# A change to a kernel

A Trainium2 kernel in Tile. Each change is traced through the code before it is run; then its result is given, and at the end why.

## The inputs

From the reference program:

~~~python
kernel_name = 'mk_conv_preact_d2_conv_nchw384_d61436'
def setup_inputs(seed: int = 0):
    np.random.seed(seed)
    _w = jnp.asarray
    def _rec_inputs():
        import jax
        import jax.numpy as jnp
        _gk = jax.random.key(seed)
        x = -0.0003483 + 1 * jax.random.normal(jax.random.fold_in(_gk, 1), (1, 384, 192, 192), jnp.float32)
        return x
    x = _rec_inputs()
    def _L0_conv_setup():
        import jax, jax.numpy as jnp
        import numpy as np
        from jax import lax
        DIM = 384
        HEADS = 8
        DS = 2
        def _topk_softmax(attn, kk):
            idx = lax.top_k(attn, kk)[1]
            mask = jax.nn.one_hot(idx, attn.shape[-1], dtype=attn.dtype).sum(-2)
            return jax.nn.softmax(jnp.where(mask > 0, attn, -jnp.inf), axis=-1)
        key = jax.random.key(seed)
        ks = jax.random.split(key, 6)
        d = DIM
        x = jax.random.normal(ks[0], (1, d, 192, 192), jnp.float32)
        w_qkv = jax.random.normal(ks[1], (3 * d, d), jnp.float32) * 0.02
        b_qkv = jnp.zeros((3 * d,), jnp.float32)
        w_dw = jax.random.normal(ks[2], (3 * d, 1, 3, 3), jnp.float32) * 0.1
        b_dw = jnp.zeros((3 * d,), jnp.float32)
        w_proj = jax.random.normal(ks[3], (d, d), jnp.float32) * 0.02
        b_proj = jnp.zeros((d,), jnp.float32)
        temperature = jnp.ones((HEADS, 1, 1), jnp.float32)
        a1 = jnp.array([0.2], jnp.float32)
        a2 = jnp.array([0.2], jnp.float32)
        a3 = jnp.array([0.2], jnp.float32)
        a4 = jnp.array([0.2], jnp.float32)
        return {'x': x, 'w_qkv': w_qkv, 'b_qkv': b_qkv, 'w_dw': w_dw, 'b_dw': b_dw, 'w_proj': w_proj, 'b_proj': b_proj, 'temperature': temperature, 'a1': a1, 'a2': a2, 'a3': a3, 'a4': a4}
    _L0_conv_all = _L0_conv_setup()
    _L0_conv_in = {k: v for k, v in _L0_conv_all.items() if k in ('w_qkv', 'b_qkv', 'w_dw', 'b_dw', 'w_proj', 'b_proj', 'temperature', 'a1', 'a2', 'a3', 'a4', )}
    del _L0_conv_all
    def _L1_conv_setup():
        import jax, jax.numpy as jnp
        import numpy as np
        STRIDE = 1
        PAD = 3
        def _dwconv(x, w, stride, pad):
            C = x.shape[1]
            return jax.lax.conv_general_dilated(x, w, window_strides=(stride, stride), padding=[(pad, pad), (pad, pad)], dimension_numbers=('NCHW', 'OIHW', 'NCHW'), feature_group_count=C)
        key = jax.random.key(seed)
        k1, k2 = jax.random.split(key)
        x = jax.random.normal(k1, (16, 384, 64, 64), dtype=jnp.float32)
        k_sz = 7
        fan_out = 1 * k_sz * k_sz
        std = np.sqrt(2.0 / fan_out).astype(np.float32)
        weight = jax.random.normal(k2, (384, 1, k_sz, k_sz), dtype=jnp.float32) * std
        return {'x': x, 'weight': weight}
    _L1_conv_all = _L1_conv_setup()
    _L1_conv_in = {k: v for k, v in _L1_conv_all.items() if k in ('weight', )}
    del _L1_conv_all
    return {
        "x": x,
        "L0_conv_w_qkv": _L0_conv_in["w_qkv"],
        "L0_conv_b_qkv": _L0_conv_in["b_qkv"],
        "L0_conv_w_dw": _L0_conv_in["w_dw"],
        "L0_conv_b_dw": _L0_conv_in["b_dw"],
        "L0_conv_w_proj": _L0_conv_in["w_proj"],
        "L0_conv_b_proj": _L0_conv_in["b_proj"],
        "L0_conv_temperature": _L0_conv_in["temperature"],
        "L0_conv_a1": _L0_conv_in["a1"],
        "L0_conv_a2": _L0_conv_in["a2"],
        "L0_conv_a3": _L0_conv_in["a3"],
        "L0_conv_a4": _L0_conv_in["a4"],
        "L1_conv_weight": _L1_conv_in["weight"],
    }
~~~

## The kernel

This version passes the check below. Parts that the changes do not touch are left out, as marked.

~~~python
from contextlib import ExitStack
import concourse.bass as bass
import concourse.tile as tile
from concourse import mybir
from concourse.masks import make_identity
from concourse._compat import with_exitstack
F32 = mybir.dt.float32
AF = mybir.ActivationFunctionType
ALU = mybir.AluOpType
AX = mybir.AxisListType
P = 128
C = 384
KT = C // P
O3 = 3 * C
CT = O3 // P
HW = 192
PS = HW // 2
HEADS = 8
HC = C // HEADS
# ... lines 20 to 22 left out
PR = 4
NB = PS // PR
IR = 2 * PR
BLK = IR * HW
PB = PR * PS
SUB = BLK // 512
NX = 3
# ... lines 30 to 41 left out
    for ct in range(KT)
# ... lines 43 to 50 left out
TR = 32
NT = HW // TR
CP = 4
NJ = HW // CP
# ... lines 55 to 61 left out
ONE = TOP + HALO * NQ
# ... lines 63 to 66 left out
RB = 2
NBC = TR // RB
PBC = NT * PS
UT = 2
FIRST = NBC - 3
# ... lines 72 to 90 left out
):
    nc = tc.nc
    PSUM = bass.MemoryType.PSUM
    xv = x.rearrange("(t p) n -> p t n", p=P)
    const = ctx.enter_context(tc.tile_pool(name="const", bufs=1))
# ... lines 96 to 110 left out
    for kt in range(KT):
# ... lines 112 to 127 left out
    wq = const.tile([P, KT, O3], F32, name="wq")
    wp = const.tile([P, KT, C], F32, name="wp")
    bq = const.tile([P, CT], F32, name="bq")
    wd = const.tile([P, CT, 9], F32, name="wd")
# ... lines 132 to 158 left out
        ps = pool.tile([P, KT, n], F32, name=name)
# ... lines 160 to 172 left out
        for kt in range(KT):
# ... lines 174 to 181 left out
    def norm_of(ps, mid, mean, rstd, name):
# ... lines 183 to 186 left out
        last = nc.gpsimd.tensor_tensor(rstd, rstd, halfneg, ALU.pow).ins
        nc.vector.tensor_tensor(mean, mid, g[:, :, 0], ALU.add)
        return last
    def along_free(dst, src, pool, name, tag=None, pin=lambda ins: ins):
        ps = pool.tile([P, C], F32, name=f"af_{name}", tag=tag or f"af_{name}")
        for t in range(KT):
            dg = const.tile([P, P], F32, name=f"dg_{name}_{t}", tag="dg", bufs=KT)
            nc.vector.tensor_scalar_mul(dg, ident, src[:, t : t + 1])
            pin(nc.tensor.matmul(ps[:, t * P : (t + 1) * P], ones, dg, start=True, stop=True))
        nc.vector.tensor_copy(dst, ps)
    ssq = const.tile([P, 2 * KT, NB], F32, name="ssq")
# ... lines 198 to 200 left out
    rowp = bctx.enter_context(tc.tile_pool(name="rowp", bufs=1))
    ROW = (NT + 2) * (PS + 2)
    def row_tiles(pool, name, n):
        t = pool.tile([P, n * KT * ROW], F32, name=name)
        rows = [
            t[:, k * ROW : (k + 1) * ROW].rearrange("p (t c) -> p t c", c=PS + 2)
# ... lines 207 to 209 left out
    vrows, rowbuf = row_tiles(rowp, "rows", 3)
    xctx = ExitStack()
    xpool = xctx.enter_context(tc.tile_pool(name="xpool", bufs=NX))
    parkp = xctx.enter_context(tc.tile_pool(name="parkp", bufs=1))
    def load_x(b, name):
        xb = xpool.tile([P, KT, BLK], F32, name=f"{name}{b}", tag="xb")
        nc.sync.dma_start(xb, xv[:, :, b * BLK : (b + 1) * BLK])
        return xb
    z = parkp.tile([P, RUN + 4 * P], F32, name="z")
    nc.vector.memset(z[:, 0:RUN], 1.0)
    nc.vector.memset(z[:, RUN:], 0.0)
# ... lines 221 to 229 stand in the diff
    begun_qk = begun_qk[4:] + begun_qk[:4]
    spots = [rowbuf[:, k * 512 : (k + 1) * 512] for k in range(3 * KT * ROW // 512)]
    more = parkp.tile([P, len(begun_qk) - 4 - len(spots), 512], F32, name="more")
    spots += [more[:, k] for k in range(more.shape[1])]
    sums_qk = {}
    mean0 = const.tile([P, KT], F32, name="mean0")
    rstd0 = const.tile([P, KT], F32, name="rstd0")
    chmean = const.tile([P, KT], F32, name="chmean")
    TWO = KT - 1
    OVER = TWO * P // GC * GC + GC - TWO * P
    keep = tc.keep_in_program_order
    with tc.tile_pool(name="stp", bufs=1) as stp, tc.tile_pool(name="xsp", bufs=5) as xsp:
        st = stp.tile([P, KT, NB * SUB, 6], F32, name="st0")
        EP = P // OVER
        EN = HW * HW // EP
# ... lines 245 to 247 left out
        nc.sync.dma_start(xe, bass.AP(x.tensor, x.offset + TWO * P * HW * HW, [[EN, P], [1, EN]]))
# ... lines 249 to 253 left out
        nc.gpsimd.affine_select(
            out=of, in_=of, compare_op=ALU.is_ge, fill=0.0, base=-(P + OVER - GC),
# ... lines 256 to 259 left out
        nc.gpsimd.memset(whole[:, 0:OVER], 0.0)
        none = stp.tile([P, CT], F32, name="none")
        nc.gpsimd.memset(none, 0.0)
        def summed(kt, b, n, t):
# ... lines 264 to 270 stand in the diff
                        ps[:, 0:n], lhs, rhs, start=(i == 0), stop=(i == len(terms) - 1)
                    )
                )
            return ps[:, 0:n]
        def sel(kt, jt):
            return gsel[:, kt, jt * P : (jt + 1) * P]
        def aggregate(kt, lo, hi, name):
            mv = stp.tile([P, 2], F32, name=f"mv0_{kt}_{name}")
            nc.vector.bn_aggr(mv, st[:, kt, lo * SUB : hi * SUB, :].rearrange("p n s -> p (n s)"))
            return mv
        def moments(mv, mid, name):
            d = stp.tile([P, 2], F32, name=f"ds0_{name}")
            nc.vector.tensor_tensor(d[:, 0:1], mv[:, 0:1], mid, ALU.subtract)
            nc.vector.tensor_tensor(d[:, 1:2], d[:, 0:1], d[:, 0:1], ALU.mult)
            nc.vector.tensor_tensor(d[:, 1:2], d[:, 1:2], mv[:, 1:2], ALU.add)
            return d
        def both(kt, most, mid):
            last = moments(aggregate(kt, 0, NX, "last"), mid, f"{kt}_last")
            nc.vector.scalar_tensor_tensor(most, last, NX / NB, most, ALU.mult, ALU.add)
            return most
        def normed(kt, ps, mid):
            g = stp.tile([P, 2], F32, name=f"norm0_{kt}")
            rstd = rstd0[:, kt : kt + 1]
            nc.vector.tensor_scalar_mul(g, ps, 1.0 / GC)
            nc.vector.tensor_tensor(rstd, g[:, 0:1], g[:, 0:1], ALU.mult)
            last = nc.vector.scalar_tensor_tensor(
                rstd, g[:, 1:2], GN_EPS, rstd, ALU.add, ALU.subtract
            ).ins
            power = nc.gpsimd.tensor_tensor(rstd, rstd, halfneg[:, 0:1], ALU.pow).ins
            nc.vector.tensor_tensor(mean0[:, kt : kt + 1], mid, g[:, 0:1], ALU.add)
# ... lines 301 to 306 left out
        for b in reversed(range(NB)):
# ... lines 308 to 323 left out
            if b < NX:
                xb = held[b][:, 0:TWO]
            else:
                xb = xsp.tile([P, TWO, BLK], F32, name=f"xs{b}", tag="xs")
            nc.sync.dma_start(xb, xv[:, 0:TWO, b * BLK : (b + 1) * BLK])
            for kt in range(TWO):
                summed(kt, b, 1, xb[:, kt])
            if b == NB - 1:
# ... lines 332 to 340 left out
        for kt in range(TWO):
            normed(kt, total(f"gs0_{kt}", 2, terms[kt]), mids[:, kt : kt + 1])
        for kt in range(TWO):
            nc.vector.tensor_tensor(
                chmean[:, kt : kt + 1], ds[kt][:, 0:1], mids[:, kt : kt + 1], ALU.add
            )
        for lo, hi in ((0, 2 * C), (2 * C, O3)):
            for kt in range(TWO):
# ... lines 349 to 355 stand in the diff
                    nc.tensor.matmul(
                        ps, wq[:, kt, ct * P : (ct + 1) * P], rows[:, kt, :, g * 64 : (g + 1) * 64],
                        start=(kt == 0), stop=(kt == TWO - 1), skip_group_check=True,
                    )
                )
            if i < len(spots):
                nc.scalar.copy(spots[i], ps)
# ... lines 363 to 367 left out
        kt = TWO
        mid = mids[:, kt : kt + 1]
        for b in [*range(NB - 2, NX, -2), NX, *reversed(range(NX))]:
            n = 2 if b > NX else 1
            if b == NX - 1:
                most = aggregate(kt, NX, NB, "most")
# ... lines 374 to 382 left out
            if b < NX:
                xb = held[b][:, kt]
            else:
                xb = xsp.tile([P, TWO, BLK], F32, name=f"xt{b}", tag="xs")
                xb = xb.rearrange("p k n -> p (k n)")[:, 0 : n * BLK]
            loaded = nc.sync.dma_start(xb, xv[:, kt, b * BLK : (b + n) * BLK]).ins
            summed(kt, b, n, xb)
        d = both(kt, dm, mid)
# ... lines 391 to 397 stand in the diff
                    bias_ps[:, ct : ct + 1], wq[:, kt, ct * P : (ct + 1) * P],
                    mean0[:, kt : kt + 1], start=False, stop=(ct == CT - 1 and kt == KT - 1),
                    skip_group_check=True,
                )
            )
        keep(
            nc.tensor.matmul(
                bias_ps[:, 0:CT], ident, none, start=True, stop=False, skip_group_check=True
            )
        )
        for ct in range(2 * KT):
            for kt in range(TWO):
                leave(ct, kt)
    for i in range(3):
        w = wq[:, TWO, i * C : (i + 1) * C]
        nc.scalar.mul(w, w, rstd0[:, TWO : TWO + 1])
    with tc.issue_after(loaded):
# ... lines 415 to 422 left out
    with tc.issue_after(settled):
        nc.vector.tensor_reduce(sumd, wd, AX.X, ALU.add)
    negb = const.tile([P, CT], F32, name="negb")
    bdb = const.tile([P, CT], F32, name="bdb")
    def fill(dst, ct, *shape):
# ... lines 428 to 430 left out
        src = ones[:, 0:n]
        if len(shape) == 2:
            src = src.rearrange("p (a b) -> p a b", b=shape[1])
        nc.scalar.mul(dst, src, negb[:, ct : ct + 1])
    def row_borders(tiles):
        for ct, t in enumerate(tiles):
            fill(t[:, :, 0 : PS + 2 : PS + 1], 2 * KT + ct, NT + 2, 2)
            fill(t[:, 0, :], 2 * KT + ct, PS + 2)
            fill(t[:, NT + 1, :], 2 * KT + ct, PS + 2)
    order = [(FIRST + i) % NBC for i in range(NBC)]
# ... lines 441 to 443 left out
    def image_rows(ct, b, t0, nt):
        return bass.AP(
            x.tensor,
            x.offset + (ct * P * HW + t0 * TR + b * RB) * HW,
            [[HW * HW, P], [TR * HW, nt], [1, RB * HW]],
        )
    def convolve(i, t0, ct, xb, pin):
        b, rows = order[i], place(i)
        o = (2 * KT + ct) * P
        ps = pv.tile([P, UT, 512], F32, name=f"pv{b}_{t0}_{ct}", tag="pv")
        for u in range(UT):
            for kt in range(KT):
                pin(
                    nc.tensor.matmul(
                        ps[:, u, 0 : RB * HW], wq[:, kt, o : o + P], xb[:, u, kt, :],
                        start=(kt == 0), stop=(kt == KT - 1),
                    )
                )
        pin(
            nc.vector.tensor_reduce(
                rows[ct][:, 1 + t0 : 1 + t0 + UT, 1 : PS + 1],
                ps[:, :, 0 : RB * HW].rearrange("p u (a w b) -> p u w a b", a=2, b=2),
                AX.XY,
                ALU.max,
            )
        )
    with ExitStack() as bx:
        padp = bx.enter_context(tc.tile_pool(name="padp", bufs=1))
        qkp = bx.enter_context(tc.tile_pool(name="qkp", bufs=5))
        trp = bx.enter_context(tc.tile_pool(name="trp", bufs=1))
# ... lines 474 to 514 stand in the diff
            for i0 in range(0, TR + 2 * HALO, GR)
        ]
        with tc.issue_after(loaded):
            for kt in range(KT):
                cs = slice(kt * P, (kt + 1) * P)
                for f in (ONE, BOT + HALO * NQ):
                    nc.sync.dma_start(
                        wh[f - TOP : f - TOP + 2, cs].rearrange("f c n -> c f n"),
                        z[:, RUN : RUN + 2 * P].rearrange("p (f n) -> p f n", f=2),
                    )
                    for k in range(2):
                        one = f + k == ONE
# ... lines 527 to 535 stand in the diff
            while ins.ins.engine == mybir.EngineType.PE and between and next(between[0], between) is between:
                between.pop(0)
            return ins
        def pooled(b, ct, xb, taps):
            rows = xb.rearrange("p t (r c) -> p t r c", c=HW)
            t = ring[ct]
            r0 = 1 + b % 3 * PR
            for g in range(3):
# ... lines 544 to 550 stand in the diff
                    ins = nc.tensor.matmul(
                        ps,
                        wq[:, kt, ct * P : (ct + 1) * P],
                        rows[:, kt, :, g * 64 : (g + 1) * 64],
                        start=(kt == 0),
                        stop=(kt == KT - 1),
                        skip_group_check=begun is not None,
                    )
                    if b > 1:
                        pinned(ins)
                ins = nc.vector.tensor_reduce(
                    t[:, r0 : r0 + PR, 1 + g * 32 : 1 + (g + 1) * 32],
                    ps.rearrange("p (h a w b) -> p h w a b", h=PR, a=2, b=2),
                    AX.XY,
                    ALU.max,
                )
                if b > 1:
                    pinned(ins)
                some(taps, 2)
        def biases():
            for ct in range(CT):
                for kt in range(TWO if ct < 2 * KT else 0, KT):
                    leave(ct, kt)
            nc.vector.tensor_tensor(negb, bias_ps[:, 0:CT], bq, ALU.subtract)
            nc.vector.tensor_tensor(bdb, sumd, negb, ALU.mult)
            nc.vector.tensor_tensor(bdb, bd, bdb, ALU.subtract)
            for ct in range(2 * KT):
                fill(ring[ct][:, :, 0 : PS + 2 : PS + 1], ct, 3 * PR + 2, 2)
                fill(ring[ct][:, 0, :], ct, PS + 2)
        def bordered(b, ct):
            t = ring[ct]
            row = slice(1, PS + 1)
            if b % 3 == 0 and b > 0:
                nc.scalar.copy(t[:, 3 * PR + 1, row], t[:, 1, row])
            if b == NB - 1:
                fill(t[:, 3 * PR + 1, :], ct, PS + 2)
            elif b % 3 == 2:
# ... lines 588 to 595 stand in the diff
                w = wd[:, ct, tap : tap + 1]
                if tap == 0:
                    pin(
                        nc.vector.tensor_scalar(
                            acc, src, w, bdb[:, ct : ct + 1], ALU.mult, ALU.add
                        )
                    )
                else:
                    into = dst if tap == 8 else acc
                    pin(nc.vector.scalar_tensor_tensor(into, src, w, acc, ALU.mult, ALU.add))
                yield
        def some(taps, n):
            for _ in range(n):
# ... lines 609 to 628 stand in the diff
                for lo in range(0, C, PAIR):
                    multiplied = keep(
                        nc.tensor.matmul(
                            grams[0:PAIR, lo : lo + PAIR],
                            sides[0][:, j, lo : lo + PAIR],
                            sides[1][:, j, lo : lo + PAIR],
                            start=False,
                            stop=(b == NB - 1 and j == PB // P - 1),
                            skip_group_check=True,
                        )
                    ).ins
                    yield
        nc.tensor.matmul(
# ... lines 642 to 672 stand in the diff
            nc.vector.tensor_reduce(rn, ssq, AX.X, ALU.add)
            nc.gpsimd.tensor_tensor(rn, rn, halfpos, ALU.pow)
            nc.vector.tensor_scalar_max(rn, rn, 1e-12)
            nc.vector.reciprocal(rn, rn)
            tps = ptr.tile([P, C], F32, name="tps", tag="tr")
            for t in range(KT):
                keep(
                    nc.tensor.matmul(
                        tps[:, t : t + 1], hsel[:, t * P : (t + 1) * P], tmpr, start=True,
                        stop=True,
                    )
# ... lines 684 to 748 stand in the diff
        lower = ap.tile([P, HH, HH], F32, name="lower")
        nc.gpsimd.memset(lower, 1.0)
        nc.gpsimd.affine_select(
            out=lower, in_=lower, compare_op=ALU.is_gt, fill=0.0, base=0,
            pattern=[[1, HH], [-1, HH]], channel_multiplier=0,
        )
        scaled = ap.tile([P, C], F32, name="scaled")
        nc.vector.tensor_tensor(scaled[0:PAIR], grams[0:PAIR], rkb[0:PAIR], ALU.mult)
        att = ap.tile([P, KT, HC], F32, name="att")
        for i, (mt, r0, r1, h) in enumerate(PIECES):
            eng = (nc.gpsimd, nc.scalar)[i % 2]
            o = mt * P - h // 2 * PAIR
            eng.dma_start(att[r0:r1, mt, :], scaled[o + r0 : o + r1, h * HC : (h + 1) * HC])
        scores = nc.vector.tensor_tensor(
            att, att, rn[:, 0:KT].unsqueeze(2).to_broadcast([P, KT, HC]), ALU.mult
        )
        yield
        rank = ap.tile([P, KT, HC], F32, name="rank")
        after = ap.tile([P, HH], F32, name="after")
        with tc.issue_after(scores.ins):
            nc.vector.tensor_reduce(after, lower.rearrange("p d e -> p e d"), AX.X, ALU.add)
        firsts = ap.tile([P, KT, HH], F32, name="firsts")
        seconds = ap.tile([P, KT, HH], F32, name="seconds")
        before, behind = [ap.tile([P, KT, HC], F32, name=n) for n in ("before", "behind")]
        for mt in range(KT):
            full = [P, HH, HH]
            sq = ap.tile(full, F32, name=f"sq{mt}", tag="sq")
            nc.vector.tensor_tensor(
                sq,
                att[:, mt, 0:HH].unsqueeze(1).to_broadcast(full),
# ... lines 779 to 839 left out
        for i, (mt, r0, r1, h) in enumerate(PIECES):
# ... lines 841 to 845 left out
            ps = ptr.tile([P, C], F32, name=f"aT{dt}", tag="tr")
# ... lines 847 to 864 left out
    for tiles in vrows[3:]:
        row_borders(tiles)
    def load_v(i, t0):
        xb = xvs[:, t0 : t0 + UT]
        for kt in range(KT):
            nc.sync.dma_start(xb[:, :, kt], image_rows(kt, order[i], t0, UT))
        return xb
    vbs, begun = {}, set()
    def depthwise_v(i, ct, dys, pin=lambda ins: ins):
        b = order[i % NBC]
        if (i, ct) not in vbs:
# ... lines 876 to 879 left out
        dst = vbs[i, ct]
        for dy in dys:
            r = b + dy - 1
            t0 = 1 + r // NBC
            rows = place(i + dy - 1)[ct]
            for j in range(3):
                src = rows[:, t0 : t0 + NT, j : j + PS]
# ... lines 887 to 896 left out
    AHEAD = 3
    with tc.tile_pool(name="ap", bufs=1) as ap:
# ... lines 899 to 905 left out
        for t0 in range(0, NT, UT):
            xb = load_v(i, t0)
# ... lines 908 to 911 left out
        for ct in range(KT):
            depthwise_v(1, ct, (0, 1))
        advance(99)
        xb = load_v(AHEAD, 0)
        for ct in range(KT):
            depthwise_v(AHEAD - 2, ct, (2,), keep)
            convolve(AHEAD, 0, ct, xb, keep)
        for _ in chain:
# ... lines 920 to 935 left out
    junk = wq[:, 0:2, 0 : RB * NT * NJ].rearrange("p k (n j) -> p k n j", j=NJ)
# ... lines 937 to 943 left out
                ps = ptr.tile([P, C], F32, name=f"po{b}_{ct}_{h}", tag="tr")
# ... lines 945 to 958 left out
    def project(i, ot, gl, pin=lambda ins: ins):
# ... lines 960 to 962 left out
        for h in range(2):
            ps = ptr.tile([P, C], F32, name=f"pr{b}_{ot}_{h}", tag="tr")
# ... lines 965 to 973 left out
            pin(
                nc.scalar.activation(
                    yh[:, h], ps[:, 0:H], AF.Identity, bias=bpm[:, ot : ot + 1],
                    accum_out=ysum[:, ot, b, h : h + 1],
# ... lines 978 to 986 left out
    def residual(i, ot, y, xr, pin):
        b = order[i % NBC]
        flat = sxs[(i * KT + ot) % len(sxs)]
        xq = xr.rearrange("p t (a j e) -> p a t j e", a=RB, e=CP)
# ... lines 991 to 1049 left out
    for i in range(AHEAD, NBC):
        j = i - 2
        for ct in range(KT if i > AHEAD else 0):
            if ct == 0:
                xb = load_v(i, 0)
# ... lines 1055 to 1057 left out
        xb = load_v(i, UT)
        for ct in range(KT):
# ... lines 1060 to 1067 left out
        xb = load_v(i, 2 * UT)
# ... lines 1069 to 1075 left out
        for _ in sums[2]:
# ... lines 1077 to 1079 left out
        for ct in range(KT):
            depthwise_v(j, ct, dys[1:] if (j, ct) == (NBC - 1, 0) else dys, keep)
    before = [()] * KT
    for j in range(NBC - 2, NBC + 1):
        gl = attend(j, keep)
        after = []
# ... lines 1086 to 1095 left out
        before = after
    for ot in range(KT):
        for _ in before[ot]:
# ... lines 1099 to 1101 left out
    with ExitStack() as ex_:
# ... lines 1103 to 1106 left out
        wide = ex_.enter_context(tc.tile_pool(name="wide", bufs=1))
        data = [P, CB, NT, JP]
# ... lines 1109 to 1112 left out
        outp = ex_.enter_context(tc.tile_pool(name="outp", bufs=2))
# ... lines 1114 to 1160 left out
        part = wide.tile([P, 4], F32, name="part")
        for k, (base, q) in enumerate(((TOP, 0), (BOT, 0), (TOP, NQ - HALO), (BOT, NQ - HALO))):
# ... lines 1163 to 1185 left out
        with tc.tile_pool(name="gps1", bufs=1, space=PSUM) as gps:
# ... lines 1187 to 1207 left out
        pc = ex_.enter_context(tc.tile_pool(name="pc", bufs=4, space=PSUM))
# ... lines 1209 to 1247 left out
        for kt in range(1, KT):
            nc.vector.tensor_scalar_mul(offs[:, kt, :], ones, off1[:, kt : kt + 1])
        nc.sync.dma_start(wh[ONE - TOP].rearrange("(t p) n -> p t n", p=P), offs)
        def borders(n):
            main, aux = mains[n]
            cs = span(n)
            def border(t, lo, hi, j, k, nj):
                part = t[lo:hi, :, :, j : j + nj]
# ... lines 1256 to 1297 left out
        def spread(n, apart, res=None, qs=range(CP), copies=None):
# ... lines 1299 to 1315 left out
        last = None
        later = {2 * kt: kt for kt in range(1, KT)}
        for n in range(steps):
# ... lines 1319 to 1326 left out
            apart = outp.tile([P, CP, 2, NT * NJ], F32, name=f"apart{n}", tag="apart", bufs=3)
            ahead = {}
# ... lines 1329 to 1413 left out
    arrays, args = {}, []
# ... lines 1415 to 1427 left out
~~~

## The check

Each version is built for the chip and then run in the instruction-level simulator with its race detector on. The run must end, and the outputs must be finite and agree with the reference within bounds. A version can fail by a data race, a semaphore race, a deadlock, NaN or inf, wrong values, a read of memory that it has not written, or a refusal by the build. The simulator fills memory that was never written with NaN and refuses most reads of bytes that still belong to an earlier tile. Tile gives a tile its slot at its first write; tiles of one tag take their slots in the order in which the code first writes them, while other ready work may be reordered; a deadlock over slots is found when the kernel is built.

## Change 1, to the kernel above

~~~diff
--- before.py
+++ after.py
@@ -221,9 +221,18 @@
     psx = ExitStack()
     pgram = psx.enter_context(tc.tile_pool(name="pgram", bufs=1, space=PSUM))
     grams = pgram.tile([P, C], F32, name="grams")
-    ptr = psx.enter_context(tc.tile_pool(name="ptr", bufs=3, space=PSUM))
     qx = ExitStack()
-    pq = qx.enter_context(tc.tile_pool(name="pq", bufs=4, space=PSUM))
+    pb = qx.enter_context(tc.tile_pool(name="pb", bufs=1, space=PSUM))
+    bank_da = pb.tile([P, 3, 512], F32, name="bank_da")
+    bank_bc = pb.tile([P, 3, 512], F32, name="bank_bc")
+    bank_r = pb.tile([P, 512], F32, name="bank_r")
+    def turns_of(banks):
+        k = -1
+        while True:
+            k += 1
+            yield banks[k % len(banks)]
+    small = turns_of([bank_da[:, 1], bank_da[:, 2], bank_r])
+    large = turns_of([bank_bc[:, 0], bank_bc[:, 1], bank_bc[:, 2], bank_da[:, 0]])
     held = {b: xpool.tile([P, KT, BLK], F32, name=f"xs{b}", tag="xb") for b in range(NX)}
     begun_qk = [(0, ct, g) for ct in range(2 * KT) for g in range(3)]
     begun_qk += [(1, ct, g) for ct in range(2) for g in range(3)]
@@ -264,7 +273,7 @@
             for j in range(n * SUB):
                 nc.vector.bn_stats(st[:, kt, b * SUB + j, :], t[:, j * 512 : (j + 1) * 512])
         def total(name, n, terms):
-            ps = ptr.tile([P, C], F32, name=name, tag="tr")
+            ps = next(small)
             for i, (lhs, rhs) in enumerate(terms):
                 keep(
                     nc.tensor.matmul(
@@ -349,7 +358,7 @@
                 nc.scalar.mul(wq[:, kt, lo:hi], wq[:, kt, lo:hi], rstd0[:, kt : kt + 1])
         def begin(i):
             b, ct, g = begun_qk[i]
-            ps = pq.tile([P, 512], F32, name=f"pq{b}_{ct}_{g}_begun", tag="pq")
+            ps = next(large)
             rows = held[b].rearrange("p t (r c) -> p t r c", c=HW)
             for kt in range(TWO):
                 keep(
@@ -391,7 +400,7 @@
         ps = total("gs0_2", 2, [(sel(1, 2), ds[1]), (shared[:, P:], de), (whole, d)])
         stats0, settled = normed(kt, ps, mid)
         nc.vector.tensor_tensor(chmean[:, kt : kt + 1], d[:, 0:1], mid, ALU.add)
-        bias_ps = ptr.tile([P, C], F32, name="bias_ps", tag="tr")
+        bias_ps = next(small)
         def leave(ct, kt):
             keep(
                 nc.tensor.matmul(
@@ -474,41 +483,42 @@
         gwp = bx.enter_context(tc.tile_pool(name="gwp", bufs=1))
         def weights(kt, i0, i1):
             g = gwp.tile([P, GR, GQ, TR], F32, name=f"g{kt}_{i0}", tag="g")
-            nc.gpsimd.memset(g, 0.0)
+            keep(nc.gpsimd.memset(g, 0.0))
             for kr in range(KS):
                 lo, hi = max(i0, kr), min(i1, kr + TR)
                 if lo < hi:
-                    nc.gpsimd.tensor_copy(
+                    keep(nc.gpsimd.tensor_copy(
                         bass.AP(
                             g.tensor,
                             g.offset + ((lo - i0) * GQ + CP - 1) * TR + lo - kr,
                             [g.ap[0], [TR, KS], [GQ * TR + 1, hi - lo]],
                         ),
                         w7s[:, kt, kr, :].unsqueeze(2).to_broadcast([P, KS, hi - lo]),
-                    )
+                    ))
+            yield
             lo, hi = max(i0, HALO), min(i1, HALO + TR)
             cs = slice(kt * P, (kt + 1) * P)
             for v in range(CP if lo < hi else 0):
-                nc.gpsimd.dma_start(
+                keep(nc.gpsimd.dma_start(
                     wt[v * TR + lo - HALO : v * TR + hi - HALO, cs].rearrange("f c n -> c f n"),
                     bass.AP(
                         g.tensor,
                         g.offset + ((lo - i0) * GQ + v) * TR,
                         [g.ap[0], [GQ * TR, hi - lo], [1, 2 * P]],
                     ),
-                )
+                ))
             for i in range(i0, i1):
                 if HALO <= i < HALO + TR:
                     continue
                 f = i * NQ if i < HALO else BOT - TOP + (i - HALO - TR) * NQ
-                nc.gpsimd.dma_start(
+                keep(nc.gpsimd.dma_start(
                     wh[f : f + NQ, cs].rearrange("f c n -> c f n"),
                     bass.AP(
                         g.tensor,
                         g.offset + (i - i0) * GQ * TR,
                         [g.ap[0], [TR, NQ], [1, P]],
                     ),
-                )
+                ))
         pieces = [
             (kt, i0, min(i0 + GR, TR + 2 * HALO))
             for kt in range(KT)
@@ -527,9 +537,10 @@
                         nc.sync.dma_start(
                             sh[f + k - TOP, cs], z[:, 0:RUN] if one else z[:, RUN : 2 * RUN]
                         )
-        ring = []
-        for ct in range(2 * KT):
-            ring.append(padp.tile([P, 3 * PR + 2, PS + 2], F32, name=f"ring{ct}"))
+        rings = [
+            padp.tile([P, 2, 3 * PR + 2, PS + 2], F32, name=f"ring{pair}") for pair in range(KT)
+        ]
+        ring = [rings[ct // 2][:, 1 - ct % 2] for ct in range(2 * KT)]
         between = []
         def pinned(ins):
             keep(ins)
@@ -544,7 +555,7 @@
                 begun, there = sums_qk.pop((b, ct, g), (None, False))
                 ps = begun
                 if not there:
-                    ps = pq.tile([P, 512], F32, name=f"pq{b}_{ct}_{g}", tag="pq")
+                    ps = next(large)
                     if begun is not None:
                         nc.scalar.copy(ps, begun)
                 for kt in range(KT) if begun is None else (TWO,):
@@ -588,8 +599,7 @@
                 nc.scalar.copy(t[:, 0, row], t[:, 3 * PR, row])
         def depthwise(b, ct, dst, pin):
             r0 = b % 3 * PR
-            acc = ptr.tile([P, C], F32, name=f"acc{b}_{ct}", tag="tr")
-            acc = acc.rearrange("p (r c) -> p r c", c=PS)
+            acc = sum_bank(b)[:, 0:C].rearrange("p (r c) -> p r c", c=PS)
             for tap in range(9):
                 i, j = divmod(tap, 3)
                 src = ring[ct][:, r0 + i : r0 + i + PR, j : j + PS]
@@ -609,20 +619,22 @@
                 next(taps, None)
         Q = 32
         def squares(b, ct, t):
-            junk = ptr.tile([P, C], F32, name=f"junk{b}_{ct}", tag="tr")
-            nc.scalar.activation(junk, t, AF.Square, accum_out=ssq[:, ct, b : b + 1])
+            keep(nc.scalar.activation(t, t, AF.Square, accum_out=ssq[:, ct, b : b + 1]))
         def turned(side, turns):
             for a in range(P // Q):
                 for f in range(P // Q):
-                    nc.scalar.copy(
-                        side[f * Q : (f + 1) * Q].rearrange("p c (t n) -> p t c n", n=P)[
-                            :, :, :, a * Q : (a + 1) * Q
-                        ],
-                        turns[a * Q : (a + 1) * Q].rearrange("p t (c n) -> p t c n", n=P)[
-                            :, :, :, f * Q : (f + 1) * Q
-                        ],
-                    )
-                yield
+                    copy = nc.gpsimd.tensor_copy if a == f else nc.scalar.copy
+                    keep(
+                        copy(
+                            side[f * Q : (f + 1) * Q].rearrange("p c (t n) -> p t c n", n=P)[
+                                :, :, :, a * Q : (a + 1) * Q
+                            ],
+                            turns[a * Q : (a + 1) * Q].rearrange("p t (c n) -> p t c n", n=P)[
+                                :, :, :, f * Q : (f + 1) * Q
+                            ],
+                        )
+                    )
+                    yield
         def products(b, sides):
             nonlocal multiplied
             for j in range(PB // P):
@@ -642,31 +654,88 @@
             grams, z[:, RUN : RUN + P], z[:, RUN : RUN + grams.shape[1]], start=True, stop=False,
             skip_group_check=True,
         )
-        copies, sides = iter(()), []
-        turns = multiplied = None
+        multiplied = sum_pool = None
+        turning = {}
+        sides = {}
+        def sum_bank(b):
+            if sum_pool is not None:
+                return sum_pool.tile([P, C], F32, name=f"acc{b}", tag="tr")
+            return next(small) if b == 0 else bank_r
         def pe_keep(ins):
             return keep(ins) if ins.ins.engine == mybir.EngineType.PE else ins
-        def finish(b, ct, dst, taps, now=False):
-            nonlocal copies, turns
+        waiting = []
+        def fill_in(n):
+            while n > 0 and waiting:
+                if next(waiting[0], waiting) is waiting:
+                    waiting.pop(0)
+                else:
+                    n -= 1
+        def squared(b, ct, flat):
+            squares(b, ct, flat)
+            yield
+        def sided(b, s, turns):
+            side = trp.tile(
+                [P, PB // P, C], F32, name=f"qkT{b}_{s}", tag=f"qkT{s}", bufs=2 - s
+            )
+            sides.setdefault(b, []).append(side)
+            yield from turned(side, turns)
+        def transposed(b, ct, dst):
+            s, t = divmod(ct, KT)
+            if (b, s) not in turning:
+                turning[b, s] = [
+                    trp.tile([P, KT, PB], F32, name=f"turns{b}_{s}", tag=f"turns{s}"), 0
+                ]
+            flat = dst.rearrange("p h w -> p (h w)")
+            ins = nc.vector.transpose(turning[b, s][0][:, t], flat)
+            if b > 0:
+                keep(ins)
+            waiting.insert(0, squared(b, ct, flat))
+            turning[b, s][1] += 1
+            if turning[b, s][1] == KT:
+                waiting.append(sided(b, s, turning.pop((b, s))[0]))
+        MOVED = (0, KT)
+        def summed_up():
+            for b in range(1, NB):
+                for ct in range(2 * KT):
+                    if ct in MOVED:
+                        continue
+                    dst = qkp.tile([P, PR, PS], F32, name=f"qk{b}_{ct}", tag="qk")
+                    for k, _ in enumerate(depthwise(b, ct, dst, keep)):
+                        if k == 8:
+                            transposed(b, ct, dst)
+                        yield
+        ready = []
+        def moved():
+            k = 0
+            for b in range(1, NB):
+                for ct in MOVED:
+                    r0 = b % 3 * PR
+                    dst = qkp.tile([P, PR, PS], F32, name=f"qk{b}_{ct}", tag="qk")
+                    flat = dst.rearrange("p h w -> p (h w)")
+                    for tap in range(9):
+                        i, j = divmod(tap, 3)
+                        src = ring[ct][:, r0 + i : r0 + i + PR, j : j + PS]
+                        w = wd[:, ct, tap : tap + 1]
+                        if tap == 0:
+                            keep(
+                                nc.scalar.activation(
+                                    dst, src, AF.Identity, bias=bdb[:, ct : ct + 1], scale=w
+                                )
+                            )
+                        else:
+                            part = parts[k % len(parts)]
+                            k += 1
+                            keep(
+                                nc.scalar.mul(part.rearrange("p (h w) -> p h w", w=PS), src, w)
+                            )
+                            keep(nc.gpsimd.tensor_tensor(flat, flat, part, ALU.add))
+                        if tap == 8:
+                            ready.append((b, ct, dst))
+                        yield
+        def finish(b, ct, dst, taps):
             some(taps, 9)
-            s, t = divmod(ct, KT)
-            if t == 0:
-                turns = trp.tile([P, KT, PB], F32, name=f"turns{b}_{s}", tag=f"turns{s}")
-            flat = dst.rearrange("p h w -> p (h w)")
-            ins = nc.vector.transpose(turns[:, t], flat)
-            if b > 0:
-                pinned(ins)
-            for _ in copies:
-                pass
-            squares(b, ct, flat)
-            if t == KT - 1:
-                side = trp.tile(
-                    [P, PB // P, C], F32, name=f"qkT{b}_{s}", tag=f"qkT{s}", bufs=2 - s
-                )
-                sides.append(side)
-                copies = turned(side, turns)
-                for _ in range(4 if now else 2):
-                    next(copies)
+            transposed(b, ct, dst)
+            fill_in(99)
         rn = const.tile([P, 2 * KT], F32, name="rn")
         rkb = const.tile([P, C], F32, name="rkb")
         def norms():
@@ -684,65 +753,254 @@
                 )
             nc.vector.tensor_tensor(rn[:, 0:KT], rn[:, 0:KT], tps[:, 0:KT], ALU.mult)
             along_free(rkb, rn[:, KT : 2 * KT], ptr, "rk", "tr", keep)
+        def weights_of(b):
+            return weights(*pieces[b]) if b < len(pieces) else iter(())
         last = None
-        for b in range(NB + 1):
-            xb, xvb = None, []
-            if b < NB:
-                xb = held.pop(b) if b in held else load_x(b, "xq")
-            else:
-                qx.close()
-                pv = psx.enter_context(tc.tile_pool(name="pv", bufs=2, space=PSUM))
-                for n in range(3):
-                    t = xpool.tile([P, 2, UT, KT, RB * HW], F32, name=f"xv_begun{n}", tag="xb")
-                    for k in range(2):
-                        i, t0 = divmod((2 * n + k) * UT, NT)
-                        for kt in range(KT):
-                            nc.sync.dma_start(t[:, k, :, kt], image_rows(kt, order[i], t0, UT))
-                        xvb += [(i, t0, ct, t[:, k]) for ct in range(KT)]
+        for b in range(2):
+            xb = held.pop(b)
             for ct in range(2 * KT):
                 dst, taps = None, iter(())
                 if b > 0:
                     dst = qkp.tile([P, PR, PS], F32, name=f"qk{b}_{ct}", tag="qk")
-                    taps = depthwise(b - 1, ct, dst, pinned if b > 1 else lambda ins: ins)
-                if b < NB:
-                    if ct == KT + 1 and b > 1:
-                        done, sides = sides[0:2], sides[2:]
-                        between.append(products(b - 2, done))
-                    if b == 0 and ct < 2:
-                        if ct == 0:
-                            pooled(b, 0, xb, taps)
-                            pooled(b, 1, xb, taps)
-                            biases()
-                    else:
-                        pooled(b, ct, xb, taps)
-                    bordered(b, ct)
+                    taps = depthwise(b - 1, ct, dst, lambda ins: ins)
+                if b == 0 and ct < 2:
+                    if ct == 0:
+                        pooled(b, 0, xb, taps)
+                        pooled(b, 1, xb, taps)
+                        biases()
+                else:
+                    pooled(b, ct, xb, taps)
+                bordered(b, ct)
                 if last is not None:
                     finish(*last)
                     last = None
                 if b > 0:
                     last = b - 1, ct, dst, taps
-                if b == NB:
-                    if ct == KT - 1:
-                        between.append(products(b - 2, sides[0:2]))
-                    some(taps, 4)
-                    convolve(*xvb.pop(0), pinned)
-                    some(taps, 5)
-                    convolve(*xvb.pop(0), pinned)
-            if b == NB:
-                finish(*last, True)
-                for _ in range(2):
-                    convolve(*xvb.pop(0), pinned)
-                norms()
-                for _ in products(b - 1, sides[2:4]):
+            if b == 0:
+                with tc.issue_after(stats0):
+                    for _ in weights_of(b):
+                        pass
+        finish(*last)
+        flat = more.rearrange("p k n -> p (k n)")
+        HN = PB
+        parts = [flat[:, k * HN : (k + 1) * HN] for k in range(4)]
+        combos = flat[:, 4 * HN : 4 * HN + KT * 5 * P].rearrange(
+            "p (o k n) -> p o k n", k=5, n=P
+        )
+        mixes = [
+            rowbuf[:, k * 4 * HN : (k + 1) * 4 * HN].rearrange("p (k n) -> p k n", n=HN)
+            for k in range(3)
+        ]
+        shared5 = [rowbuf[:, (12 + k) * HN : (13 + k) * HN] for k in range(2)]
+        added = [
+            rowbuf[:, (14 + 2 * k) * HN : (16 + 2 * k) * HN].rearrange("p (k n) -> p k n", n=HN)
+            for k in range(2)
+        ]
+        ratio = const.tile([P, 2], F32, name="ratio")
+        keep(nc.vector.reciprocal(ratio, rstd0[:, 0:2]))
+        keep(nc.vector.tensor_tensor(ratio[:, 0:1], ratio[:, 0:1], rstd0[:, 1:2], ALU.mult))
+        keep(nc.vector.tensor_tensor(ratio[:, 1:2], ratio[:, 1:2], rstd0[:, 0:1], ALU.mult))
+        def wq_of(kt, ct):
+            return wq[:, kt, ct * P : (ct + 1) * P]
+        for pair in range(KT):
+            one, two = 2 * pair, 2 * pair + 1
+            s1, s2, s3, s4, a22 = [combos[:, pair, k] for k in range(5)]
+            tt = nc.gpsimd.tensor_tensor
+            keep(nc.gpsimd.tensor_scalar_mul(a22, wq_of(1, two), ratio[:, 1:2]))
+            keep(tt(s1, wq_of(0, two), a22, ALU.add))
+            keep(tt(s2, s1, wq_of(0, one), ALU.subtract))
+            keep(tt(s3, wq_of(0, one), wq_of(0, two), ALU.subtract))
+            keep(nc.gpsimd.tensor_scalar_mul(s4, s2, ratio[:, 0:1]))
+            keep(tt(s4, wq_of(1, one), s4, ALU.subtract))
+            keep(nc.gpsimd.tensor_scalar_mul(a22, a22, -1.0))
+        groups = [(b, pair, half) for b in range(2, NB) for pair in range(KT) for half in range(2)]
+        xbs = {2: held.pop(2)}
+        def block_of(xb, kt, s, half):
+            return xb[:, kt].rearrange("p (h s w) -> p s h w", s=2, w=HW)[
+                :, s, :, half * PS : (half + 1) * PS
+            ]
+        def prescaled(b, half):
+            keep(
+                nc.scalar.mul(
+                    mixes[(2 * b + half) % 3][:, 0:2].rearrange("p k (h w) -> p k h w", w=PS),
+                    xbs[b][:, 1].rearrange("p (h s w) -> p s h w", s=2, w=HW)[
+                        :, :, :, half * PS : (half + 1) * PS
+                    ],
+                    ratio[:, 0:1],
+                )
+            )
+        def mixed(b, half):
+            t4, t2, t1, t3 = [
+                mixes[(2 * b + half) % 3][:, k].rearrange("p (h w) -> p h w", w=PS)
+                for k in range(4)
+            ]
+            b11, b12 = [block_of(xbs[b], 0, s, half) for s in range(2)]
+            tt = nc.gpsimd.tensor_tensor
+            keep(tt(t1, b12, b11, ALU.subtract))
+            keep(tt(t3, t2, b12, ALU.subtract))
+            yield
+            keep(tt(t2, t3, b11, ALU.add))
+            keep(tt(t4, t2, t4, ALU.subtract))
+        def product(ps, lhs, rhs, start=False):
+            keep(
+                nc.tensor.matmul(
+                    ps[:, 0:HN], lhs, rhs, start=start, stop=True, skip_group_check=True
+                )
+            )
+        def bank_of(n):
+            return bank_da[:, 1 + n % 2]
+        def share(n):
+            b, pair, half = groups[n]
+            product(bank_of(n), combos[:, pair, 0], mixes[(2 * b + half) % 3][:, 2], True)
+            keep(nc.scalar.copy(shared5[n % 2], bank_of(n)[:, 0:HN]))
+        def base(n):
+            b, pair, half = groups[n]
+            product(bank_of(n), wq_of(0, 2 * pair), block_of(xbs[b], 0, 0, half), True)
+            keep(nc.scalar.copy(bank_bc[:, n % 2, 0:HN], bank_of(n)[:, 0:HN]))
+        def second(n):
+            b, pair, half = groups[n]
+            product(bank_of(n), wq_of(1, 2 * pair), block_of(xbs[b], 1, 0, half))
+        taps = summed_up()
+        apart = moved()
+        grammed = iter(())
+        loose = iter(())
+        mixing = iter(())
+        prescaled(2, 0)
+        for _ in mixed(2, 0):
+            pass
+        prescaled(2, 1)
+        mixing = mixed(2, 1)
+        next(mixing)
+        share(0)
+        base(0)
+        second(0)
+        ahead, behind = (2, 2, 2, 2, 2, 0), (5, 4, 4, 4, 4, 5)
+        for n, (b, pair, half) in enumerate(groups):
+            s = n % 6
+            more_to_come = n + 1 < len(groups)
+            begun = b > 2 or s > 1
+            if s == 0:
+                if b + 1 < NB:
+                    xbs[b + 1] = load_x(b + 1, "xq")
+                loose = weights_of(b - 1)
+            if s == 5:
+                grammed = products(b - 2, sides.pop(b - 2))
+            one, two = 2 * pair, 2 * pair + 1
+            t4, t2, t1, t3 = [mixes[(2 * b + half) % 3][:, k] for k in range(4)]
+            s1, s2, s3, s4, a22 = [combos[:, pair, k] for k in range(5)]
+            into_b, into_c, into_d = bank_bc[:, n % 2], bank_bc[:, 2], bank_da[:, 0]
+            product(into_b, s2, t2)
+            keep(nc.scalar.copy(into_c[:, 0:HN], into_b[:, 0:HN]))
+            some(grammed, 4)
+            product(bank_of(n), wq_of(2, one), block_of(xbs[b], 2, 0, half))
+            if begun:
+                some(apart, 1)
+            product(into_b, s3, t3)
+            keep(nc.scalar.copy(into_d[:, 0:HN], into_b[:, 0:HN]))
+            if more_to_come:
+                share(n + 1)
+            if s % 2 == 0 and (b > 2 or s > 0):
+                bb, p = (b, s // 2 - 1) if s else (b - 1, KT - 1)
+                bordered(bb, 2 * p)
+                bordered(bb, 2 * p + 1)
+            product(into_c, s4, block_of(xbs[b], 1, 1, half))
+            product(into_c, wq_of(2, one), block_of(xbs[b], 2, 1, half))
+            if begun:
+                some(apart, 1)
+            fill_in(3)
+            product(into_b, wq_of(2, two), block_of(xbs[b], 2, 1, half))
+            if more_to_come:
+                base(n + 1)
+            t = added[n % 2]
+            keep(
+                nc.vector.tensor_tensor(
+                    t,
+                    bank_bc[:, n % 2 : 3 : 2 - n % 2, 0:HN],
+                    shared5[n % 2].unsqueeze(1).to_broadcast([P, 2, HN]),
+                    ALU.add,
+                )
+            )
+            if begun:
+                some(taps, ahead[s])
+            product(into_d, a22, t4)
+            product(into_d, wq_of(2, two), block_of(xbs[b], 2, 0, half))
+            if b + 1 < NB and s in (3, 5):
+                prescaled(b + 1, int(s == 5))
+            if begun:
+                some(apart, 1)
+            fill_in(4)
+            if s == 0:
+                for _ in mixing:
                     pass
-                for args in xvb:
-                    convolve(*args, pe_keep)
-            if b == 2:
-                for tiles in vrows:
-                    row_borders(tiles)
-            if b < len(pieces):
-                with tc.issue_after(stats0):
-                    weights(*pieces[b])
+            elif s in (1, 2):
+                next(loose, None)
+            elif b + 1 < NB:
+                if s in (3, 5):
+                    mixing = mixed(b + 1, int(s == 5))
+                next(mixing, None)
+            if more_to_come:
+                second(n + 1)
+            keep(
+                nc.vector.tensor_tensor(
+                    t, bank_da[:, 0 : 2 + n % 2 : 1 + n % 2, 0:HN], t, ALU.max
+                )
+            )
+            r0 = 1 + b % 3 * PR
+            wide = t.rearrange("p k (h w e) -> p k h w e", w=PS // 2, e=2)
+            keep(
+                nc.vector.tensor_tensor(
+                    rings[pair][:, :, r0 : r0 + PR, 1 + half * (PS // 2) : 1 + (half + 1) * (PS // 2)],
+                    wide[:, :, :, :, 0], wide[:, :, :, :, 1], ALU.max,
+                )
+            )
+            if begun:
+                some(taps, behind[s])
+            if s in (0, 2, 3, 5):
+                while ready and s in (2, 5):
+                    transposed(*ready.pop(0))
+        xbs.clear()
+        bordered(NB - 1, 2 * KT - 2)
+        bordered(NB - 1, 2 * KT - 1)
+        some(taps, 4)
+        qx.close()
+        pv = psx.enter_context(tc.tile_pool(name="pv", bufs=2, space=PSUM))
+        ptr = psx.enter_context(tc.tile_pool(name="ptr", bufs=3, space=PSUM))
+        sum_pool = ptr
+        xvb = []
+        for n in range(3):
+            t = xpool.tile([P, 2, UT, KT, RB * HW], F32, name=f"xv_begun{n}", tag="xb")
+            for k in range(2):
+                i, t0 = divmod((2 * n + k) * UT, NT)
+                for kt in range(KT):
+                    nc.sync.dma_start(t[:, k, :, kt], image_rows(kt, order[i], t0, UT))
+                xvb += [(i, t0, ct, t[:, k]) for ct in range(KT)]
+        between.append(grammed)
+        for k in range(12):
+            convolve(*xvb.pop(0), pinned)
+            some(taps, 5)
+            some(apart, 3)
+            while ready:
+                transposed(*ready.pop(0))
+            fill_in(99)
+            for bb in (NB - 2, NB - 1):
+                if len(sides.get(bb, ())) == 2 and bb == NB - 2:
+                    between.append(products(bb, sides.pop(bb)))
+        for _ in apart:
+            pass
+        for _ in taps:
+            pass
+        while ready:
+            transposed(*ready.pop(0))
+        fill_in(99)
+        for _ in range(2):
+            convolve(*xvb.pop(0), pinned)
+        norms()
+        for _ in products(NB - 1, sides.pop(NB - 1)):
+            pass
+        for args in xvb:
+            convolve(*args, pe_keep)
+        for tiles in vrows:
+            row_borders(tiles)
     xctx.close()
     def attention(ap):
         HH = HC // 2
~~~

### Trace

1. Hunks in order.
- a. `ptr` (3 banks) and `pq` (4) give way to pool `pb`: `bank_da` and `bank_bc` (3 banks each) and `bank_r` (1), with rotations `small` and `large`.
- b. `total`, `begin`, `bias_ps` and `pooled` draw from those rotations.
- c. `weights` becomes a generator, its GpSimd work under `keep`.
- d. Six `ring` tiles become views of three `rings`.
- e. `acc` comes from `sum_bank`; `squares` works in place; the diagonal copies of `turned` go to GpSimd.
- f. New generators `summed_up`, `moved`, `sided`, `transposed`, `fill_in`.
- g. Blocks 0 and 1 run the old way; blocks 2 to 23 use a Winograd-Strassen product with scratch in `more` and `rowbuf`.
- h. Tail: `pv` and `ptr` open after `qx.close()`; `row_borders(vrows)` moves to the end.

2. PSUM space: 1+3+3+1 = 8 banks, then 1+4+3 = 8. Both fit. GpSimd's new operands (`combos`, `mixes`, `wq`, `ratio`, the x blocks in `xbs`, `flat`, `part`, `side`, `turns`) are all SBUF. Each new VectorE operation has at most one PSUM tensor input.

3. Scratch bounds. PB = 384, ROW = 8·98 = 784, `rowbuf` holds 7056 columns; `added[1]` ends at 18·384 = 6912. `spots` has 13 entries, `begun_qk` 24, so `more` is 7·512 = 3584; `combos` ends at 1536+1920 = 3456. Both are in bounds. All spots are popped in blocks 0 and 1.

4. Is `bias_ps` reused while live? The number of `total` calls is in left-out lines and shifts only the phase of `small`. After `bias_ps`, the next draw is `acc` for b = 0. `depthwise` is a generator, first advanced in loop b = 1, after `biases()` has read `bias_ps` in loop b = 0. Accumulators for b = 0 rotate over three banks with at most two open: `finish(*last)` drains ct−1 during ct. The four parked begun sums are the last four draws of `large`, given the rotation `begun_qk[4:] + begun_qk[:4]`; those are (0,0,0..2) and (0,1,0). `pooled(0,0)` consumes three without drawing, `pooled(0,1)` consumes the fourth at g = 0 before drawing at g = 1. The copy-then-accumulate path finds its bits set by the earlier whole-bank group.

5. Algebra. With r = `ratio[0]` = rstd1/rstd0, A11 = wq(0,one), A12 = wq(1,one)/r, A21 = wq(0,two), A22 = wq(1,two)/r = `a22`; B21, B22 are the x rows scaled by r. S1 = A21+A22, S2 = S1−A11, S3 = A11−A21, `s4` = wq(1,one) − r·S2 = r·S4, applied to unscaled x. T1 = B12−B11, T3 = B22−B12 (`t2` holds B22), T2 = T3+B11, T4 = T2−B21. All match Winograd. `into_b` = P1+P6+P7+kt2 term, plus P5: C22. `into_c` = U2+P3+kt2, plus P5: C12. `into_d` = U3−P4+kt2: C21. `bank_of` = P1+P2+kt2: C11. `share` reads index 2, which is `t1`.

6. Slices. n even: `bank_bc[0:3:2]` = banks 0, 2; n odd: `[1:3:1]` = 1, 2; so t = (C22, C12). `bank_da[0:2:1]` = (D, bank 1), odd `[0:3:2]` = (D, bank 2): (C21, C11). Index 0 is channel `two`, and `ring[ct] = rings[ct // 2][:, 1 - ct % 2]` puts odd ct at 0. Consistent.

7. Written-bits for `start=False` onto ScalarE copies. The Trainium skill, "PSUM — Partial Sum Buffer", states that such a matmul adds only where a matmul left the bit set. `bank_bc[0..2]` and `bank_da[0]` last held `pooled` groups over all 512 columns and never see `start=True` again, so the bits stay set. `bank_of` gets `start=True` on columns 0:384 and accumulates only there. `base(n+1)` overwrites `bank_bc[(n+1)%2]` after group n−1's add has read it; `share(n+1)` writes `bank_of(n+1)` after group n−1's max. The same page warns of same-bank collisions between engines; Tile tracks banks within a tensor and orders these pairs.

8. `mixes` rotation. Slot (2b+half)%3: at b = 2, half 0 uses 1, half 1 uses 2. `prescaled(3,0)` at s = 3 writes 0, which is free; mixing finishes at s = 4, before `share(n+1)` at s = 5. `prescaled(3,1)` at s = 5 writes slot 1, last read at s = 4; `t1` is made at s = 5, before `share` at s = 0, and `t2`, `t4` at s = 0, before s = 1.

9. Tap pacing. `taps`: 12 + 26 = 38 per block against a need of 4·9 = 36; does it run ahead? Block 2 gives s = 2..5: (2+4)·3 + 5 = 23. After block 3 that would be 61, after block b 23+38(b−2). Recount: `ahead` = 2·5+0 = 10, `behind` = 5+16+5 = 26, total 36, which agrees. So 23 at the end of block b+1 for depthwise(b). Depthwise(b) needs row r0+5, written by pooling b+1 (and by `bordered(b+1)` when b%3 = 2).

10. Walk for depthwise(1), order ct 1, 2, 4, 5. s = 2: `bordered(2,0/1)` done, 6 taps of ct 1. s = 3: 2 ahead, then 4 behind: tap 8 of ct 1, taps 0 to 2 of ct 2 (rows r0..r0+3 only). s = 4: `bordered(2,2/3)` first; 6 taps finish ct 2 (18), pair 1 being pooled at s = 2, 3. s = 5: five taps after the write of pair 2: ct 4 taps 0 to 4, rows r0+1..r0+4, all block b. Next s = 0: `bordered(2,4/5)` precedes taps 5 to 8 and ct 5 begins (30); s = 1 ends at 36. For b%3 = 2, only taps 6 to 8 read row 13, after `bordered`. Row 0 is rewritten by `bordered` at b%3 = 2, when depthwise(b−1) has r0 = 4. Overwrite: pooling b+2 writes pair 2 at s = 4, after ct 5 ends at s = 1.

11. `apart`: 3 per step, 18 per block. ct 0 runs s = 2..4; its first tap precedes `bordered` at s = 2 but reads rows r0..r0+3 only. ct 3 runs s = 5, 0, 1; its taps 0 to 2 read row r0, which is not rewritten until pair 1 is next pooled at s = 2.

12. `sides` timing. The q side of block b−1 completes at s = 5 (`ready` ct 0); the k side at next s = 2 (ct 3). From there `fill_in` gives 7 at s = 3, 7 at s = 4, and `sides.pop(b - 2)` comes at the start of s = 5. Generator `sided` yields 16 times, so the k side's last copies are untraced at the pop. `products` is lazy; `some(grammed, 4)` at s = 5 precedes that step's `fill_in(3)`.

13. Count exactly. At s = 5 end: waiting has squared(ct 0), q `sided`. s = 0: `fill_in(3)`: square, 2 copies; ct 4's transpose adds a square; `fill_in(4)`: square, 3 copies (5). s = 1: 7 copies (12); ct 5 square queued. s = 2: square, 2, then 4 would be 18, so q ends at 16 with 2 unused. Then square(ct 3) and k `sided` queue. s = 3: square, 2 copies (a = 0); tap 8 of ct 1 falls after `fill_in(4)`, giving 6. s = 4: square(ct 1), 2, 4: 12 copies, a = 0..2. The a = 3 copies, columns 96:128 of each t, are untraced at s = 5's `some(grammed, 4)`.

14. Those four matmuls read `sides[1][:, j, lo : lo + PAIR]`. PAIR's definition is left out; `h // 2 * PAIR` points to 96, four per j. j = 0 covers lo = 0, 96, 192, 288, so columns 96:128 of `qkT{b}_1`, a fresh tile, are read before being written. Block 1 at b = 3 has the same count: ct 1 of block 2 squared at s = 4, 12 copies. Block 0 is safe through `fill_in(99)`.

15. Forecast. Steps 2 to 11 close. Step 14 stands: at b = 3, s = 5, the matmul with lo = 96 reads k-side bytes still belonging to block 0's tile (`bufs=1`), fixed by trace order. The finding depends on the yield count of step 13, where a slip is possible. Expected failure: a refused read of unwritten memory.

Verdict before the run: it reads memory that it has not written, or goes out of bounds (chance of passing: 30 in 100).

### Result

The version read memory that it had not written, or went out of bounds.

~~~text
RuntimeError: Attempt to read data for sbuf tensor qkT1_1_1355 (id: 127) accessed memory that's potentially conflicting with
  - qkT0_1_943 (line 677, id: 110)
~~~

## Trying a fix

Steps 13 and 14 found this fault. The message's `qkT1_1` is the k side of block 1, read in group b = 3, s = 5; `qkT0_1` is the earlier tile whose bytes its four unwritten copies leave. The repair must trace those copies before `products` starts.

~~~diff
--- before.py
+++ after.py
@@ -885,4 +885,5 @@
                 loose = weights_of(b - 1)
             if s == 5:
+                fill_in(99)
                 grammed = products(b - 2, sides.pop(b - 2))
             one, two = 2 * pair, 2 * pair + 1
~~~

At s = 5 the queue holds the square of ct 2 and the last four k-side copies. `fill_in(99)` traces all five before the first gram matmul, so every column is written. The q side of the next block joins the queue only later in that step, so the other counts stay. No space is added, and the old k tile's matmuls end at s = 1. A second fault in the long product loop or tail, such as a race or deadlock, remains the main risk. Chance of passing: 72 in 100.

The patched version passed the check.

The run passed, which confirms that tracing the queued copies before `products` starts removes the refused read. It gives no copy count, and the patched version was not run on a chip. The patch cures the fault. It gives up the spreading of the square of ct 2 and the last four k-side copies over s = 5: they now precede that step's gram matmuls. Moving the pop to the next s = 0, with the products of the last pop placed in the tail, was another place to mend.

## Why change 1 failed

The rule comes from the code and the check: most reads of a tile's bytes are refused unless the bytes were written under its name before. `sided` appends the tile to `sides` at its first advance, while `turned` needs 16 advances to fill it. The original kernel drained them with `for _ in copies: pass` in `finish`. A chip would add products with the previous block's k values into `grams` (inferred, not run).

The trace in hindsight. The forecast was right, and steps 13 and 14 decided it. The message gives no count; a recount bears out the 12 copies that step 15 doubted.

Step 13: "square, 3 copies (5)" and "7 copies (12)" are false. ct 4's tap 8 is advance 27, after `fill_in(4)` at 25, so s = 0 ends at 6 copies and s = 1 adds a square and 6. The total holds.

Step 10: "rows r0+1..r0+4, all block b" is false; taps 0 to 4 read r0..r0+4.

Step 9's "38" was corrected there to 36.

Step 1f is false in part: `transposed` and `fill_in` contain no `yield` and are plain functions, while the new generators `turns_of`, `squared` and `mixed` are missing from its list.

Steps 4 and 14 rested on left-out lines (the `total` calls, PAIR).

To carry over. When a change interleaves a producer generator and a consumer generator by fixed turn counts, count the producer's yields up to each advance of the consumer, including turns taken by other queued generators, and check that the bytes which that advance reads are already written. Here the matmul with lo = 0 read only written columns, and the one with lo = 96 did not. A tile's presence in a list such as `sides` shows only that its filling has begun.
